# Pool-engine start-up fills and their ordering in a two-layer pre-norm GNN kernel written in raw Bass

A Trainium2 kernel in raw Bass, reviewed for correctness before it was run.

## The reference

~~~python
import numpy as np
import jax
import jax.numpy as jnp
def _softmax(x, axis=-1):
    return jax.nn.softmax(x, axis=axis)
def _gelu(x):
    return jax.nn.gelu(x, approximate=True)
def _silu(x):
    return jax.nn.silu(x)
def _sigmoid(x):
    return jax.nn.sigmoid(x)
def _layernorm(x, axis=-1, eps=1e-05):
    m = jnp.mean(x, axis=axis, keepdims=True)
    v = jnp.var(x, axis=axis, keepdims=True)
    return (x - m) / jnp.sqrt(v + eps)
def _scatter_add(tgt, idx, src, axis=0):
    return tgt.at[idx].add(src)
def _segment_sum(src, seg, n):
    return jax.ops.segment_sum(src, seg, n)
kernel_name = 'mk_gnn_preln_d2_gnn_r8_4fd009'
def setup_inputs(seed: int=0):
    np.random.seed(seed)
    _w = jnp.asarray
    def _rec_inputs():
        import jax
        import jax.numpy as jnp
        _gk = jax.random.key(seed)
        x = -0.0002117 + 1 * jax.random.normal(jax.random.fold_in(_gk, 1), (1250, 512), jnp.float32)
        _s = jax.random.randint(jax.random.fold_in(_gk, 2), (20000,), 0, 1250, jnp.int32)
        _d = jax.random.randint(jax.random.fold_in(_gk, 3), (20000,), 0, 1250, jnp.int32)
        _loop = jnp.arange(1250, dtype=jnp.int32)
        src = jnp.concatenate([_s, _d, _loop])
        dst = jnp.concatenate([_d, _s, _loop])
        _o = jnp.argsort(dst, stable=True)
        src = src[_o]
        dst = dst[_o]
        edge_attr_512 = -8.16379e-05 + 0.999858 * jax.random.normal(jax.random.fold_in(_gk, 12), (41250, 512), jnp.float32)
        return (x, src, dst, edge_attr_512)
    x, src, dst, edge_attr_512 = _rec_inputs()
    def _L0_gnn_setup():
        import jax, jax.numpy as jnp
        import numpy as np
        N_NODES = 6250
        N_EDGES = 50000
        IN_DIM = 512
        OUT_DIM = 512
        key = jax.random.key(seed)
        k1, k2, k3, k4 = jax.random.split(key, 4)
        x = jax.random.normal(k1, (N_NODES, IN_DIM), dtype=jnp.float32)
        edge_index = jax.random.randint(k2, (2, N_EDGES), 0, N_NODES, dtype=jnp.int64)
        W = jax.random.normal(k3, (OUT_DIM, IN_DIM), dtype=jnp.float32) / np.sqrt(IN_DIM)
        b = jax.random.normal(k4, (OUT_DIM,), dtype=jnp.float32) * 0.01
        return {'x': x, 'edge_index': edge_index, 'W': W, 'b': b}
    _L0_gnn_all = _L0_gnn_setup()
    _L0_gnn_in = {k: v for k, v in _L0_gnn_all.items() if k in ('W', 'b')}
    del _L0_gnn_all
    def _L1_gnn_setup():
        import jax, jax.numpy as jnp
        import numpy as np
        N_NODES = 2500
        N_EDGES = 25000
        N_SEG = 16
        EXTENT = 32
        N_PATHS = 64
        OP_SIZE = N_SEG * EXTENT
        key = jax.random.key(seed)
        k1, k2, k3, k4, k5, k6 = jax.random.split(key, 6)
        x_nodes = jax.random.normal(k1, (N_NODES, OP_SIZE), dtype=jnp.float32)
        x_edges = jax.random.normal(k2, (N_EDGES, OP_SIZE), dtype=jnp.float32)
        path_coeffs = jax.random.normal(k3, (N_PATHS,), dtype=jnp.float32)
        src = jax.random.randint(k4, (N_EDGES,), 0, N_NODES, dtype=jnp.int64)
        dst = jax.random.randint(k5, (N_EDGES,), 0, N_NODES, dtype=jnp.int64)
        path_indices = jax.random.randint(k6, (N_PATHS, 3), 0, N_SEG, dtype=jnp.int64)
        return {'x_nodes': x_nodes, 'x_edges': x_edges, 'path_coeffs': path_coeffs, 'src': src, 'dst': dst, 'path_indices': path_indices}
    _L1_gnn_all = _L1_gnn_setup()
    _L1_gnn_in = {k: v for k, v in _L1_gnn_all.items() if k in ('path_coeffs', 'path_indices')}
    del _L1_gnn_all
    return {'x': x, 'src': src, 'dst': dst, 'edge_attr_512': edge_attr_512, 'L0_gnn_W': _L0_gnn_in['W'], 'L0_gnn_b': _L0_gnn_in['b'], 'L1_gnn_path_coeffs': _L1_gnn_in['path_coeffs'], 'L1_gnn_path_indices': _L1_gnn_in['path_indices']}
def reference(x, src, dst, edge_attr_512, L0_gnn_W, L0_gnn_b, L1_gnn_path_coeffs, L1_gnn_path_indices):
    import jax
    import jax.numpy as jnp
    def _L0_gnn_ref(x, edge_index, W, b):
        import jax, jax.numpy as jnp
        import numpy as np
        N_NODES = 6250
        N_EDGES = 50000
        IN_DIM = 512
        OUT_DIM = 512
        n = x.shape[0]
        loops = jnp.arange(n, dtype=edge_index.dtype)
        row = jnp.concatenate([edge_index[0], loops])
        col = jnp.concatenate([edge_index[1], loops])
        deg = jax.ops.segment_sum(jnp.ones(row.shape[0], dtype=x.dtype), row, num_segments=n)
        dis = jax.lax.rsqrt(deg)
        norm = dis[row] * dis[col]
        h = x @ W.T + b
        out = jax.ops.segment_sum(norm[:, None] * h[row], col, num_segments=n)
        return jax.nn.relu(out)
    def _L1_gnn_ref(x_nodes, x_edges, path_coeffs, src, dst, path_indices):
        import jax, jax.numpy as jnp
        import numpy as np
        N_NODES = 2500
        N_EDGES = 25000
        N_SEG = 16
        EXTENT = 32
        N_PATHS = 64
        OP_SIZE = N_SEG * EXTENT
        n_nodes = x_nodes.shape[0]
        x1 = x_nodes[src].reshape(-1, N_SEG, EXTENT)
        x2 = x_edges.reshape(-1, N_SEG, EXTENT)
        i1, i2, i3 = (path_indices[:, 0], path_indices[:, 1], path_indices[:, 2])
        contrib = path_coeffs[None, :, None] * x1[:, i1, :] * x2[:, i2, :]
        edge_out = jnp.zeros((x2.shape[0], N_SEG, EXTENT), x_nodes.dtype).at[:, i3, :].add(contrib)
        out = jnp.zeros((n_nodes, OP_SIZE), x_nodes.dtype).at[dst].add(edge_out.reshape(-1, OP_SIZE))
        return out
    edge_index = jnp.stack([src, dst])
    h = jnp.maximum(_layernorm(x, axis=-1), 0.0)
    x = x + _L0_gnn_ref(h, edge_index, L0_gnn_W, L0_gnn_b)
    h = jnp.maximum(_layernorm(x, axis=-1), 0.0)
    x = x + _L1_gnn_ref(h, edge_attr_512, L1_gnn_path_coeffs, src, dst, L1_gnn_path_indices)
    return x
_drawn_inputs = setup_inputs
def setup_inputs(seed=0):
    import zlib
    import numpy as np
    out = dict(_drawn_inputs(seed))
    spreads = {}
    factors = {'L0_gnn_b': 7.841}
    for name, (base, spread) in spreads.items():
        noise = np.random.default_rng([zlib.crc32(name.encode()), seed]).standard_normal(out[name].shape)
        drawn = base * np.exp(spread * noise) if base else spread * noise
        out[name] = jnp.asarray(drawn.astype(out[name].dtype))
    for name, factor in factors.items():
        out[name] = (out[name] * factor).astype(out[name].dtype)
    return out
~~~

## The kernel before

This version failed with a data race:

~~~text
RaceCondition: Serialization hazard (Pool instruction with Q7 core 0 writing SBUF partitions 96-111 then Pool instruction with Q7 core 6 writing SBUF partitions 96-111): the earlier instruction is Pool instruction #5 and engine Pool is only synchronized with Pool instructions through #4 when the current instruction issues; two Q7 cores both reading, or both writing, the same 16 SBUF partitions at the same time can corrupt data and hang the Pool engine (seen on trn2 hardware). Make the Pool engine wait for the earlier instruction's completion before it issues the current one.
Earlier instruction:
I-177 :  PL Memset out=[dt.float32@x1_mem_set+1484288:[[15360, 32], [1, 512]]] mode=Const constant=0  update:S[pads_set]++1
Current instruction:
I-178 :  PL Memset out=[dt.int32@x1_mem_set+12512:[[15360, 128], [1, 330]]] mode=Const constant=8192  update:S[pads_set]++1
~~~

~~~python
import concourse.bass as bass
from concourse import mybir
from contextlib import ExitStack
def gnn_layers_kernel(nc, x, src, dst, edge_attr, W, bias, coeffs, paths, out):
    fp32, bf16, fp16 = mybir.dt.float32, mybir.dt.bfloat16, mybir.dt.float16
    i32, i16, u32 = mybir.dt.int32, mybir.dt.int16, mybir.dt.uint32
    ALU, ACT, AX = mybir.AluOpType, mybir.ActivationFunctionType, mybir.AxisListType
    ds = bass.ds
    P = 128
    N, D = x.shape
    E = edge_attr.shape[0]
    NP = coeffs.shape[0]
    U = 32
    EPS = 1e-5
    C = -(-N // P)
    LAST = N - (C - 1) * P
    K = D // P
    T = 15
    TI = 2 * T
    ITEMS = -(-E // (P * TI))
    FULL = E // (P * T)
    TAIL = (E - FULL * P * T) // T
    assert FULL == 2 * ITEMS - 1 and FULL * P * T + TAIL * T == E
    COLS = ITEMS * TI
    WINDOWS = N // P + 2
    G = 4
    PG = NP // G
    TURN = 2 * G
    RING = 6
    CW = C * P
    AW = CW + P
    NOWHERE = 8192
    BANK = 512
    src_full = src[0:FULL * P * T].rearrange("(b p t) -> p b t", p=P, t=T)
    dst_full = dst[0:FULL * P * T].rearrange("(b p t) -> p b t", p=P, t=T)
    src_tail = src[FULL * P * T:E].rearrange("(p t) -> p t", t=T)
    dst_tail = dst[FULL * P * T:E].rearrange("(p t) -> p t", t=T)
    edge_full = edge_attr[0:FULL * P * T, :].rearrange("(b p t) d -> p b (t d)", p=P, t=T)
    edge_tail = edge_attr[FULL * P * T:E, :].rearrange("(p t) d -> p (t d)", t=T)
    h2_dram = nc.dram_tensor("h2_rows", (N, D), fp32).ap()
    ctx = ExitStack()
    with ctx:
        def sb(name, shape, dt):
            return ctx.enter_context(nc.sbuf_tensor(name, shape, dt))
        def sem(name):
            return ctx.enter_context(nc.semaphore(name))
        x1_mem = sb("x1_mem", [P, 2 * T * D], fp32)
        x2_mem = sb("x2_mem", [P, 2 * T * D], fp32)
        q_mem = sb("q_mem", [P, 2 * T * PG * U], fp32)
        hot_mem = sb("hot_mem", [P, 2 * T * P], fp32)
        x1 = [x1_mem[:, j * T * D:(j + 1) * T * D].rearrange("p (t d) -> p t d", d=D) for j in range(2)]
        x2 = [x2_mem[:, j * T * D:(j + 1) * T * D].rearrange("p (t d) -> p t d", d=D) for j in range(2)]
        q = [q_mem[:, s * T * PG * U:(s + 1) * T * PG * U].rearrange("p (t n u) -> p t n u", n=PG, u=U)
             for s in range(2)]
        hot = [hot_mem[:, j * T * P:(j + 1) * T * P].rearrange("p (t n) -> p t n", n=P) for j in range(2)]
        class Carve:
            def __init__(self, mem):
                self.mem, self.at = mem, 0
            def take(self, words):
                self.at += words
                return self.mem[:, self.at - words:self.at]
        in_x2, in_x1, in_q, in_hot = Carve(x2_mem), Carve(x1_mem), Carve(q_mem), Carve(hot_mem)
        h1T = in_x2.take(K * CW).rearrange("p (k n) -> p k n", k=K)
        w_rows = in_x2.take(K * D).rearrange("p (k n) -> p k n", k=K)
        wT = in_x2.take(K * D).rearrange("p (k n) -> p k n", k=K)
        h1 = in_x2.take(2 * D).rearrange("p (s n) -> p s n", s=2)
        src_hot = in_x2.take(RING * CW // 2).bitcast(bf16).rearrange("p (r n) -> p r n", r=RING)
        dst_hot = in_x2.take(RING * P // 2).bitcast(bf16).rearrange("p (r n) -> p r n", r=RING)
        iota_h = in_x2.take(CW // 2).bitcast(fp16)
        ident = in_x2.take(P)
        hw = in_x1.take(C * D).rearrange("p (c n) -> p c n", c=C)
        xs = in_x1.take(C * D).rearrange("p (c n) -> p c n", c=C)
        counts = in_x1.take(CW)
        src_f = in_x1.take(COLS)
        rel0 = in_x1.take(TI)
        bias_b = in_x1.take(D)
        stats = in_x1.take(C * 6).rearrange("p (c n) -> p c n", c=C)
        mv = in_x1.take(C * 2).rearrange("p (c n) -> p c n", c=C)
        rstd = in_x1.take(C)
        shift = in_x1.take(C)
        deg = in_x1.take(C)
        dis = in_x1.take(C)
        dst_i = in_x1.take(COLS).bitcast(i32)
        span = in_x1.take(2 * ITEMS)
        span_all = in_x1.take(2 * ITEMS)
        tmp_c = in_x1.take(COLS)
        countsT = in_q.take(C * AW).rearrange("p (c n) -> p c n", c=C)
        iota_i = hot_mem[:, 0:CW].bitcast(i32)
        y = in_hot.take(2 * D).rearrange("p (s n) -> p s n", s=2)
        h2 = in_hot.take(2 * D).rearrange("p (s n) -> p s n", s=2)
        stats2 = in_hot.take(6)
        mv2 = in_hot.take(2)
        rs2 = in_hot.take(2 * 2).rearrange("p (s n) -> p s n", s=2)
        dst_f = sb("dst_f", [P, COLS], fp32)
        src_i = sb("src_i", [P, COLS], i32)
        src_now = sb("src_now", [P, 2, T], i32)
        iota_f = sb("iota_f", [P, P], fp32)
        base_f = sb("base_f", [P, ITEMS], fp32)
        bases = sb("bases", [P, ITEMS, WINDOWS], fp32)
        meta = sb("meta", [P, 2 * ITEMS], i32)
        coef = sb("coef", [P, NP], fp32)
        path_i = sb("path_i", [1, NP * 3], i32)
        i12 = sb("i12", [1, NP, 2], i16)
        i3 = sb("i3", [1, NP], i16)
        rel1 = sb("rel1", [P, 2, T], fp32)
        S = sb("S", [P, 2, PG * U], fp32)
        acc = sb("acc", [P, D], fp32)
        ps = [ctx.enter_context(nc.psum_tensor(f"ps{i}", [P, BANK], fp32)) for i in range(8)]
        x_in, idx_in, w_in, small_in = sem("x_in"), sem("idx_in"), sem("w_in"), sem("small_in")
        pads_set, iota_done, ident_done = sem("pads_set"), sem("iota_done"), sem("ident_done")
        consts_ready, zeros_set, countsT_init = sem("consts_ready"), sem("zeros_set"), sem("countsT_init")
        span_ready, span_reduced, meta_ready = sem("span_ready"), sem("span_reduced"), sem("meta_ready")
        v_chain, a_chain, g_chain = sem("v_chain"), sem("a_chain"), sem("g_chain")
        var_ready, root_ready = sem("var_ready"), sem("root_ready")
        norm_ready, h1_ready, h1_transposed = sem("norm_ready"), sem("h1_ready"), sem("h1_transposed")
        h1T_ready, w_transposed, wT_ready = sem("h1T_ready"), sem("w_transposed"), sem("wT_ready")
        hw_summed, hw_ready = sem("hw_summed"), sem("hw_ready")
        hots_ready, hots_used = sem("hots_ready"), sem("hots_used")
        counted, counts_saved = sem("counted"), sem("counts_saved")
        counts_transposed, counts_added = sem("counts_transposed"), sem("counts_added")
        g_ready, agg_summed, y_ready = sem("g_ready"), sem("agg_summed"), sem("y_ready")
        xs_ready, h2_ready = sem("xs_ready"), sem("h2_ready")
        h2_stored, xs_stored, pad_stored = sem("h2_stored"), sem("xs_stored"), sem("pad_stored")
        x1_in = [sem(f"x1_in{j}") for j in range(2)]
        x2_in = [sem(f"x2_in{j}") for j in range(2)]
        multiplied, summed = sem("multiplied"), sem("summed")
        hot_ready, saved, s_free = sem("hot_ready"), sem("saved"), sem("s_free")
        idx_copied, out_added = sem("idx_copied"), sem("out_added")
        pool_steps = sem("pool_steps")
        def group(turn, s):
            return turn * TURN + TURN + s + 1
        def group_before(turn, s):
            return turn * TURN + s + 1
        def turns(eng, first, body):
            with eng.Fori(0, ITEMS) as item:
                one_item(eng, item, first, body)
        def one_item(eng, item, count, body):
            base = eng.value_load(meta[0:1, ds(item, 1)], min_val=0, max_val=N - 1)
            far = eng.value_load(meta[0:1, ds(item + ITEMS, 1)], min_val=0, max_val=N - 1)
            with eng.Fori(0, (far >> 7) + 1) as window:
                turn = eng.snap(count, min_val=0, max_val=ITEMS * WINDOWS - 1)
                body(item, window, turn, base)
                eng.reg_add(count, count, 1)
        def counter(eng, name):
            r = eng.alloc_register(name)
            eng.reg_mov(r, 0)
            return r
        block = ctx.enter_context(nc.Block())
        @block.sync
        def _(sp):
            sp.wait_ge(pads_set, 3)
            sp.dma_start(xs[:, 0:C - 1, :], x[0:(C - 1) * P, :].rearrange("(c p) d -> p c d", p=P)).then_inc(x_in, 16)
            sp.dma_start(xs[0:LAST, C - 1, :], x[(C - 1) * P:N, :]).then_inc(x_in, 16)
            sp.dma_start(w_rows, W.rearrange("(k p) d -> p k d", p=P)).then_inc(w_in, 16)
            sp.dma_start(bias_b, bias.rearrange("(a n) -> a n", a=1).broadcast_to([P, D])).then_inc(small_in, 16)
            sp.dma_start(coef[:, :], coeffs.rearrange("(a n) -> a n", a=1).broadcast_to([P, NP])).then_inc(small_in, 16)
            sp.dma_start(path_i[:, :], paths.rearrange("(a n) c -> a (n c)", a=1)).then_inc(small_in, 16)
            sp.wait_ge(meta_ready, 1)
            turn_count = counter(sp, "sp_turn")
            def load(j, turn, tail, b):
                sp.wait_ge(multiplied, group_before(turn, j * G + G - 1))
                if tail:
                    sp.dma_start(x2_mem[0:TAIL, j * T * D:(j + 1) * T * D], edge_tail).then_inc(x2_in[j], 16)
                else:
                    sp.dma_start(x2_mem[:, j * T * D:(j + 1) * T * D], edge_full[:, ds(b, 1), :].rearrange("p b n -> p (b n)")).then_inc(x2_in[j], 16)
            def body(item, window, turn, base):
                for j in range(2):
                    load(j, turn, False, item * 2 + j)
            def body_last(item, window, turn, base):
                load(0, turn, False, item * 2)
                load(1, turn, True, None)
            sp.wait_ge(g_ready, 1)
            with sp.Fori(0, ITEMS - 1) as item:
                one_item(sp, item, turn_count, body)
            one_item(sp, ITEMS - 1, turn_count, body_last)
        @block.gpsimd
        def _(pool):
            nc.gpsimd.memset(xs[96:P, C - 1, :], 0.0).then_inc(pads_set, 1)
            nc.gpsimd.memset(dst_i, NOWHERE).then_inc(pads_set, 1)
            nc.gpsimd.memset(src_i[:, :], 0).then_inc(pads_set, 1)
            nc.gpsimd.iota(iota_i, pattern=[[1, CW]], base=0, channel_multiplier=0).then_inc(iota_done, 1)
            nc.gpsimd.memset(ident, 0.0).then_inc(g_chain, 1)
            pool.wait_ge(g_chain, 1)
            nc.gpsimd.affine_select(out=ident, in_=ident, compare_op=ALU.not_equal, fill=1.0, base=0,
                                    pattern=[[-1, P]], channel_multiplier=1).then_inc(ident_done, 1)
            nc.gpsimd.memset(acc[:, :], 0.0).then_inc(zeros_set, 1)
            nc.gpsimd.memset(counts, 0.0).then_inc(zeros_set, 1)
            pool.wait_ge(span_ready, 1)
            nc.gpsimd.partition_all_reduce(span_all, span, P, bass.bass_isa.ReduceOp.max).then_inc(span_reduced, 1)
            nc.gpsimd.memset(countsT, 0.0).then_inc(g_chain, 1)
            pool.wait_ge(g_chain, 2)
            pool.wait_ge(ident_done, 1)
            for c in range(C):
                nc.gpsimd.tensor_copy(countsT[:, c, c * P:(c + 1) * P], ident).then_inc(countsT_init, 1)
            pool.wait_ge(zeros_set, 1)
            pool.dma_start(out[N:N + P, :], acc[:, :]).then_inc(pad_stored, 16)
            pool.wait_ge(meta_ready, 1)
            pool.wait_ge(h2_stored, 16 * C)
            pool.wait_ge(xs_stored, 16 * C)
            pool.wait_ge(pad_stored, 16)
            pool.sem_inc(s_free, 2)
            turn_count = counter(pool, "pool_turn")
            row_reg = counter(pool, "pool_row")
            i3_regs = [pool.alloc_register(f"i3_{n}") for n in range(PG)]
            def mix(turn):
                pool.wait_ge(out_added, turn * 16)
                pool.sem_inc(pool_steps, 1)
                nc.gpsimd.memset(acc[:, :], 0.0).then_inc(g_chain, 1)
                for g in range(G):
                    pool.load(i3_regs, i3[0:1, g * PG:(g + 1) * PG])
                    pool.wait_ge(saved, turn * G + g + 1)
                    for n in range(PG):
                        to = pool.snap(i3_regs[n], min_val=0, max_val=D - U)
                        last = nc.gpsimd.tensor_tensor(acc[:, ds(to, U)], acc[:, ds(to, U)],
                                                       S[:, g % 2, n * U:(n + 1) * U], ALU.add)
                    last.then_inc(s_free, 1)
                pool.wait_ge(s_free, turn * G + G + 2)
                row = pool.snap(row_reg, min_val=0, max_val=N - 1)
                pool.dma_start(out[ds(row, P), :], acc[:, :], accum_op=ALU.add).then_inc(out_added, 16)
            def body(item, window, turn, base):
                for j in range(2):
                    pool.wait_ge(multiplied, group_before(turn, j * G + G - 1))
                    nc.gpsimd.tensor_copy(src_now[:, j, :], src_i[:, ds((item * 2 + j) * T, T)]).then_inc(idx_copied, 1)
                    pool.wait_ge(idx_copied, turn * 2 + j + 1)
                    pool.sem_inc(pool_steps, 1)
                    for t in range(T):
                        pool.indirect_dma_start(x1[j][:, t, :], None, h2_dram[:, :],
                                                bass.IndirectOffsetOnAxis(ap=src_now[:, j, t:t + 1].bitcast(u32), axis=0)
                                                ).then_inc(x1_in[j], 16)
                mix(turn)
                pool.reg_mov(row_reg, base + window * P)
            turns(pool, turn_count, body)
            mix(pool.snap(turn_count, min_val=1, max_val=ITEMS * WINDOWS))
            pool.wait_ge(out_added, pool.snap(turn_count, min_val=1, max_val=ITEMS * WINDOWS) * 16 + 16)
        @block.vector
        def _(dve):
            chain = [0]
            def link(ins):
                chain[0] += 1
                ins.then_inc(v_chain, 1)
                dve.wait_ge(v_chain, chain[0])
            dve.wait_ge(iota_done, 1)
            nc.vector.tensor_copy(iota_h, iota_i).then_inc(consts_ready, 1)
            nc.vector.tensor_copy(iota_f[:, :], iota_i[:, 0:P]).then_inc(consts_ready, 1)
            dve.wait_ge(idx_in, 64)
            nc.vector.tensor_copy(src_f, src_i[:, :])
            link(nc.vector.tensor_copy(dst_f[:, :], dst_i))
            link(nc.vector.tensor_scalar(tmp_c, dst_f[:, :], -1.0, None, ALU.mult))
            nc.vector.tensor_reduce(span[:, 0:ITEMS], tmp_c.rearrange("p (i t) -> p i t", t=TI), AX.X, ALU.max)
            link(nc.vector.tensor_scalar(dst_i.bitcast(fp32), dst_f[:, :], float(NOWHERE), None, ALU.is_lt))
            link(nc.vector.tensor_tensor(tmp_c, dst_i.bitcast(fp32), dst_f[:, :], ALU.mult))
            nc.vector.tensor_reduce(span[:, ITEMS:2 * ITEMS], tmp_c.rearrange("p (i t) -> p i t", t=TI), AX.X,
                                    ALU.max).then_inc(span_ready, 1)
            dve.wait_ge(span_reduced, 1)
            link(nc.vector.tensor_scalar(base_f[:, :], span_all[:, 0:ITEMS], -1.0, None, ALU.mult))
            for k in range(WINDOWS):
                nc.vector.tensor_scalar(bases[:, :, k], base_f[:, :], float(k * P), None, ALU.add)
            link(nc.vector.tensor_tensor(tmp_c[:, 0:ITEMS], span_all[:, ITEMS:2 * ITEMS], base_f[:, :], ALU.subtract))
            link(nc.vector.tensor_copy(meta[:, 0:ITEMS], base_f[:, :]))
            nc.vector.tensor_copy(meta[:, ITEMS:2 * ITEMS], tmp_c[:, 0:ITEMS]).then_inc(meta_ready, 1)
            dve.wait_ge(x_in, 32)
            for c in range(C):
                last = nc.vector.bn_stats(stats[:, c, :], xs[:, c, :])
            link(last)
            for c in range(C):
                last = nc.vector.bn_aggr(mv[:, c, :], stats[:, c, :])
            link(last)
            nc.vector.tensor_scalar(rstd, mv[:, :, 1], EPS, None, ALU.add).then_inc(var_ready, 1)
            dve.wait_ge(root_ready, 1)
            link(nc.vector.reciprocal(rstd, rstd))
            link(nc.vector.tensor_tensor(shift, mv[:, :, 0], rstd, ALU.mult))
            nc.vector.tensor_scalar(shift, shift, -1.0, None, ALU.mult).then_inc(norm_ready, 1)
            dve.wait_ge(small_in, 48)
            pv = path_i[:, :].rearrange("a (n c) -> a n c", c=3)
            nc.vector.tensor_scalar(i12[:, :, :], pv[:, :, 0:2], U, None, ALU.mult)
            link(nc.vector.tensor_scalar(i3[:, :], pv[:, :, 2], U, None, ALU.mult))
            for k in range(K):
                dve.wait_ge(w_transposed, k + 1)
                nc.vector.tensor_copy(wT[:, k, :], ps[2 + k % 2][:, :]).then_inc(wT_ready, 1)
            for c in range(C + 1):
                if c < C:
                    dve.wait_ge(h1_transposed, c + 1)
                    nc.vector.tensor_copy(h1T[:, :, c * P:(c + 1) * P],
                                          ps[c % 2][:, :].rearrange("p (k n) -> p k n", k=K)).then_inc(h1T_ready, 1)
                if c:
                    dve.wait_ge(hw_summed, c)
                    nc.vector.tensor_tensor(hw[:, c - 1, :], ps[4 + (c - 1) % 2][:, :], bias_b, ALU.add).then_inc(hw_ready, 1)
            dve.wait_ge(consts_ready, 2)
            dve.wait_ge(countsT_init, C)
            turn_count = counter(dve, "dve_turn0")
            row_reg = counter(dve, "dve_row")
            chained = chain[0]
            def add_counts(turn):
                dve.wait_ge(counts_transposed, turn + 1)
                row = dve.snap(row_reg, min_val=0, max_val=N - 1)
                for b in range(3):
                    n = min(4, C - 4 * b)
                    to = countsT[:, 4 * b:4 * b + n, ds(row, P)]
                    last = nc.vector.tensor_tensor(to, ps[3 + b][:, 0:n * P].rearrange("p (c n) -> p c n", n=P), to, ALU.add)
                last.then_inc(counts_added, 1)
            def count_body(item, window, turn, base):
                nc.vector.tensor_scalar(rel0, dst_f[:, ds(item * TI, TI)],
                                        bases[:, ds(item, 1), ds(window, 1)].rearrange("p a b -> p (a b)"),
                                        None, ALU.subtract).then_inc(v_chain, 1)
                dve.wait_ge(v_chain, turn + (chained + 1))
                for t in range(TI):
                    dve.wait_ge(hots_used, turn * TI + (t + 1))
                    nc.vector.tensor_scalar(dst_hot[:, t % RING, :], iota_h[:, 0:P], rel0[:, t:t + 1], None, ALU.is_equal)
                    nc.vector.tensor_scalar(src_hot[:, t % RING, :], iota_h, src_f[:, ds(item * TI + t, 1)], None,
                                            ALU.is_equal).then_inc(hots_ready, 1)
                    if t == RING:
                        add_counts(turn)
                dve.reg_mov(row_reg, base + window * P)
            turns(dve, turn_count, count_body)
            add_counts(dve.snap(turn_count, min_val=1, max_val=ITEMS * WINDOWS))
            dve.wait_ge(counts_added, dve.snap(turn_count, min_val=1, max_val=ITEMS * WINDOWS) + 1)
            dve.wait_ge(hw_ready, C)
            nc.vector.tensor_reduce(deg, countsT, AX.X, ALU.add).then_inc(g_ready, 1)
            dve.wait_ge(g_ready, 1)
            nc.vector.tensor_scalar(dis, deg, 1.0, None, ALU.mult).then_inc(var_ready, 1)
            dve.wait_ge(root_ready, 2)
            nc.vector.reciprocal(dis, dis).then_inc(g_ready, 1)
            dve.wait_ge(g_ready, 2)
            for c in range(C):
                nc.vector.tensor_scalar(hw[:, c, :], hw[:, c, :], dis[:, c:c + 1], None, ALU.mult).then_inc(g_ready, 1)
            for c in range(C):
                dve.wait_ge(y_ready, c + 1)
                nc.vector.tensor_tensor(xs[:, c, :], xs[:, c, :], y[:, c % 2, :], ALU.add).then_inc(xs_ready, 1)
                dve.wait_ge(xs_ready, 5 * c + 1)
                nc.vector.bn_stats(stats2, xs[:, c, :]).then_inc(xs_ready, 1)
                dve.wait_ge(xs_ready, 5 * c + 2)
                nc.vector.bn_aggr(mv2, stats2).then_inc(xs_ready, 1)
                dve.wait_ge(xs_ready, 5 * c + 3)
                if c >= 2:
                    dve.wait_ge(h2_ready, c - 1)
                nc.vector.tensor_scalar(rs2[:, c % 2, 0:1], mv2[:, 1:2], EPS, None, ALU.add).then_inc(var_ready, 1)
                dve.wait_ge(root_ready, c + 3)
                nc.vector.reciprocal(rs2[:, c % 2, 0:1], rs2[:, c % 2, 0:1]).then_inc(xs_ready, 1)
                dve.wait_ge(xs_ready, 5 * c + 4)
                nc.vector.tensor_scalar(rs2[:, c % 2, 1:2], mv2[:, 0:1], rs2[:, c % 2, 0:1], -1.0, ALU.mult,
                                        ALU.mult).then_inc(xs_ready, 1)
            dve.sem_inc(multiplied, TURN)
            turn_count = counter(dve, "dve_turn1")
            regs = [dve.alloc_register(f"i12_{n}") for n in range(PG)]
            def product_body(item, window, turn, base):
                for j in range(2):
                    for g in range(G):
                        s = j * G + g
                        for half in range(2):
                            p0 = g * PG + half * (PG // 2)
                            dve.load(regs, i12[0:1, p0:p0 + PG // 2, :].rearrange("a n c -> a (n c)"))
                            if g == 0 and half == 0:
                                dve.wait_ge(x1_in[j], turn * (16 * T) + 16 * T)
                                dve.wait_ge(x2_in[j], turn * 16 + 16)
                            if half == 0:
                                dve.wait_ge(summed, group(turn, s - 2))
                            for n in range(PG // 2):
                                a = dve.snap(regs[2 * n], min_val=0, max_val=D - U)
                                b = dve.snap(regs[2 * n + 1], min_val=0, max_val=D - U)
                                last = nc.vector.scalar_tensor_tensor(
                                    out=q[s % 2][:, :, half * (PG // 2) + n, :], in0=x1[j][:, :, ds(a, U)],
                                    scalar=coef[:, p0 + n:p0 + n + 1], in1=x2[j][:, :, ds(b, U)],
                                    op0=ALU.mult, op1=ALU.mult)
                        last.then_inc(multiplied, 1)
            turns(dve, turn_count, product_body)
        @block.scalar
        def _(act):
            act.wait_ge(pads_set, 3)
            act.dma_start(src_i[:, 0:FULL * T].rearrange("p (b t) -> p b t", t=T), src_full).then_inc(idx_in, 16)
            act.dma_start(dst_i[:, 0:FULL * T].rearrange("p (b t) -> p b t", t=T), dst_full).then_inc(idx_in, 16)
            act.dma_start(src_i[0:TAIL, FULL * T:COLS], src_tail).then_inc(idx_in, 16)
            act.dma_start(dst_i[0:TAIL, FULL * T:COLS], dst_tail).then_inc(idx_in, 16)
            act.wait_ge(x_in, 32)
            act.wait_ge(var_ready, 1)
            nc.scalar.activation(rstd, rstd, ACT.Sqrt).then_inc(root_ready, 1)
            act.wait_ge(norm_ready, 1)
            for c in range(C):
                if c >= 2:
                    act.wait_ge(h1_transposed, c - 1)
                nc.scalar.activation(h1[:, c % 2, :], xs[:, c, :], ACT.Relu, bias=shift[:, c:c + 1],
                                     scale=rstd[:, c:c + 1]).then_inc(h1_ready, 1)
            act.wait_ge(meta_ready, 1)
            act.wait_ge(zeros_set, 2)
            turn_count = counter(act, "act_turn0")
            def save_body(item, window, turn, base):
                act.wait_ge(counts_transposed, turn + 1)
                act.wait_ge(counted, turn + 1)
                for b in range(3):
                    n = min(BANK, N - BANK * b)
                    nc.scalar.activation(counts[:, BANK * b:BANK * b + n], ps[b][:, 0:n], ACT.Copy).then_inc(counts_saved, 1)
            turns(act, turn_count, save_body)
            act.wait_ge(var_ready, 2)
            nc.scalar.activation(dis, dis, ACT.Sqrt).then_inc(root_ready, 1)
            act.wait_ge(g_ready, 2 + C)
            for c in range(C):
                rows = P if c < C - 1 else LAST
                act.wait_ge(agg_summed, c + 1)
                nc.scalar.activation(y[:, c % 2, :], ps[6 + c % 2][:, :], ACT.Relu, scale=dis[:, c:c + 1]).then_inc(y_ready, 1)
                act.wait_ge(var_ready, c + 3)
                nc.scalar.activation(rs2[:, c % 2, 0:1], rs2[:, c % 2, 0:1], ACT.Sqrt).then_inc(root_ready, 1)
                act.wait_ge(xs_ready, 5 * c + 5)
                if c >= 2:
                    act.wait_ge(h2_stored, 16 * (c - 1))
                nc.scalar.activation(h2[:, c % 2, :], xs[:, c, :], ACT.Relu, bias=rs2[:, c % 2, 1:2],
                                     scale=rs2[:, c % 2, 0:1]).then_inc(h2_ready, 1)
                act.dma_start(out[c * P:c * P + rows, :], xs[0:rows, c, :]).then_inc(xs_stored, 16)
                act.wait_ge(h2_ready, c + 1)
                act.dma_start(h2_dram[c * P:c * P + rows, :], h2[0:rows, c % 2, :]).then_inc(h2_stored, 16)
            act.wait_ge(h2_stored, 16 * C)
            turn_count = counter(act, "act_turn1")
            def one_hots(j, item, window, turn):
                act.wait_ge(summed, group_before(turn, j * G + G - 1))
                nc.scalar.activation(rel1[:, j, :], dst_f[:, ds((item * 2 + j) * T, T)], ACT.Identity, scale=-1.0,
                                     bias=bases[:, ds(item, 1), ds(window, 1)].rearrange("p a b -> p (a b)")).then_inc(a_chain, 1)
                act.wait_ge(a_chain, turn * 4 + 2 * j + 1)
                for t in range(T):
                    last = nc.scalar.activation(hot[j][:, t, :], iota_f[:, :], ACT.Abs, bias=rel1[:, j, t:t + 1])
                last.then_inc(a_chain, 1)
                act.wait_ge(a_chain, turn * 4 + 2 * j + 2)
                nc.scalar.activation(hot[j], hot[j], ACT.Relu, scale=-1.0, bias=1.0).then_inc(hot_ready, 1)
            def save(turn):
                for g in range(G):
                    act.wait_ge(summed, group_before(turn, G + g))
                    act.wait_ge(s_free, turn * G + g + 1)
                    nc.scalar.activation(S[:, g % 2, :], ps[g][:, :], ACT.Copy).then_inc(saved, 1)
            def act_body(item, window, turn, base):
                one_hots(0, item, window, turn)
                save(turn)
                one_hots(1, item, window, turn)
            turns(act, turn_count, act_body)
            save(act.snap(turn_count, min_val=1, max_val=ITEMS * WINDOWS))
        @block.tensor
        def _(pe):
            pe.wait_ge(ident_done, 1)
            pe.wait_ge(w_in, 16)
            for k in range(K):
                if k >= 2:
                    pe.wait_ge(wT_ready, k - 1)
                for o in range(K):
                    last = nc.tensor.transpose(ps[2 + k % 2][:, o * P:(o + 1) * P], w_rows[:, o, k * P:(k + 1) * P], ident)
                last.then_inc(w_transposed, 1)
            pe.wait_ge(wT_ready, K)
            for c in range(C + 1):
                if c < C:
                    pe.wait_ge(h1_ready, c + 1)
                    if c >= 2:
                        pe.wait_ge(h1T_ready, c - 1)
                    for k in range(K):
                        last = nc.tensor.transpose(ps[c % 2][:, k * P:(k + 1) * P], h1[:, c % 2, k * P:(k + 1) * P], ident)
                    last.then_inc(h1_transposed, 1)
                if c:
                    e = c - 1
                    pe.wait_ge(h1T_ready, c)
                    if e >= 2:
                        pe.wait_ge(hw_ready, e - 1)
                    for k in range(K):
                        last = nc.tensor.matmul(ps[4 + e % 2][:, :], h1T[:, k, e * P:(e + 1) * P], wT[:, k, :],
                                                start=(k == 0), stop=(k == K - 1))
                    last.then_inc(hw_summed, 1)
            pe.wait_ge(meta_ready, 1)
            pe.wait_ge(hw_ready, C)
            pe.wait_ge(zeros_set, 2)
            pe.sem_inc(hots_used, RING)
            pe.sem_inc(counts_added, 1)
            turn_count = counter(pe, "pe_turn0")
            def transpose_counts(turn):
                pe.wait_ge(counts_added, turn + 1)
                for c in range(C):
                    last = nc.tensor.transpose(ps[3 + c // 4][:, (c % 4) * P:(c % 4 + 1) * P],
                                               counts[:, c * P:(c + 1) * P], ident)
                last.then_inc(counts_transposed, 1)
            def count_body(item, window, turn, base):
                pe.wait_ge(counts_saved, turn * 3)
                for t in range(TI):
                    pe.wait_ge(hots_ready, turn * TI + (t + 1))
                    for b in range(3):
                        n = min(BANK, N - BANK * b)
                        last = nc.tensor.matmul(ps[b][:, 0:n], dst_hot[:, t % RING, :],
                                                src_hot[:, t % RING, BANK * b:BANK * b + n],
                                                start=(t == 0), stop=(t == TI - 1))
                    last.then_inc(hots_used, 1)
                    if t == RING - 1:
                        transpose_counts(turn)
                pe.nop().then_inc(counted, 1)
            turns(pe, turn_count, count_body)
            pe.wait_ge(counts_saved, pe.snap(turn_count, min_val=1, max_val=ITEMS * WINDOWS) * 3)
            transpose_counts(pe.snap(turn_count, min_val=1, max_val=ITEMS * WINDOWS))
            pe.wait_ge(g_ready, 2 + C)
            for c in range(C):
                if c >= 2:
                    pe.wait_ge(y_ready, c - 1)
                for m in range(C):
                    last = nc.tensor.matmul(ps[6 + c % 2][:, :], countsT[:, m, c * P:(c + 1) * P], hw[:, m, :],
                                            start=(m == 0), stop=(m == C - 1))
                last.then_inc(agg_summed, 1)
            turn_count = counter(pe, "pe_turn1")
            pe.wait_ge(zeros_set, 1)
            for g in range(G):
                last = nc.tensor.matmul(ps[g][:, :], acc[:, 0:P], acc[:, :], start=True, stop=True)
            last.then_inc(summed, TURN)
            def sum_body(item, window, turn, base):
                for j in range(2):
                    pe.wait_ge(hot_ready, turn * 2 + j + 1)
                    for g in range(G):
                        s = j * G + g
                        pe.wait_ge(multiplied, group(turn, s))
                        if j == 0:
                            pe.wait_ge(saved, turn * G + g + 1)
                        for t in range(T):
                            last = nc.tensor.matmul(ps[g][:, :], hot[j][:, t, :],
                                                    q[s % 2][:, t, :, :].rearrange("p n u -> p (n u)"),
                                                    start=(j == 0 and t == 0), stop=(j == 1 and t == T - 1))
                        last.then_inc(summed, 1)
            turns(pe, turn_count, sum_body)
_INS = ["x", "src", "dst", "edge_attr_512", "L0_gnn_W", "L0_gnn_b", "L1_gnn_path_coeffs", "L1_gnn_path_indices"]
def kernel(**inputs):
    import numpy as _np
    import concourse.bacc as _bacc
    from concourse import mybir as _mybir
    from concourse.bass_utils import run_bass_kernel_spmd as _run
    nc = _bacc.Bacc("TRN2", target_bir_lowering=False, num_devices=1)
    arrays, args = {}, []
    for name in _INS:
        a = _np.ascontiguousarray(inputs[name])
        arrays[f"in_{name}"] = a
        args.append(nc.dram_tensor(f"in_{name}", a.shape, _mybir.dt.from_np(a.dtype), kind="ExternalInput").ap())
    n, d = arrays["in_x"].shape
    args.append(nc.dram_tensor("out_0", (n + 128, d), _mybir.dt.float32, kind="ExternalOutput").ap())
    gnn_layers_kernel(nc, *args)
    r = _run(nc, [arrays], core_ids=[0])
    return r.results[0]["out_0"][:n]
~~~

## The change

The kernel runs a GCN layer and then a path-indexed edge tensor product over 1250 nodes and 41250 sorted edges, with hand-placed semaphores on all five engines. At start-up the Pool engine fills the padding rows of `xs` and the index tables before the loads overwrite the real part. The change makes Pool wait for the 32-partition fill of `xs` before the full-height fills that follow. Two Q7 cores then no longer write partitions 96-111 at once.

~~~diff
--- before.py
+++ after.py
@@ -175,8 +175,9 @@
             one_item(sp, ITEMS - 1, turn_count, body_last)
         @block.gpsimd
         def _(pool):
             nc.gpsimd.memset(xs[96:P, C - 1, :], 0.0).then_inc(pads_set, 1)
+            pool.wait_ge(pads_set, 1)
             nc.gpsimd.memset(dst_i, NOWHERE).then_inc(pads_set, 1)
             nc.gpsimd.memset(src_i[:, :], 0).then_inc(pads_set, 1)
             nc.gpsimd.iota(iota_i, pattern=[[1, CW]], base=0, channel_multiplier=0).then_inc(iota_done, 1)
             nc.gpsimd.memset(ident, 0.0).then_inc(g_chain, 1)
~~~

## The check

The check is the build for the chip, then a run in the instruction-level simulator with its race detector on. The run must end, and the outputs must be finite and agree with the reference within bounds. The ways it can end:

A. it passes
B. a data race: two accesses to the same memory (SBUF, PSUM or DRAM) that nothing orders, a PSUM bank conflict among them
C. a semaphore race: a wait that different increments can meet, or an increment or clear that is not ordered with a wait and can change what the wait sees
D. deadlock or hang: instructions wait on each other for ever, whether the build finds the cycle, the simulator stops, or the run times out
E. NaN or inf turns up in an output or on the way
F. wrong values: finite, but they differ from the reference by more than the check allows
G. a read of memory that was never written or still holds another tile's data, or an access out of bounds
H. the build refuses the kernel: no space, an operand or instruction that the hardware rules do not allow, or a check of the builder such as low-precision accumulation
I. the chip stops the program with an error

## The review, before the run

**The changed lines.** `xs[96:P, C - 1, :]` spans 32 partitions from 96, and the old report shows Q7 core 0 writing 96-111. `pool.wait_ge(pads_set, 1)` can be met only by that memset, since the other two increments are issued later. SP and ACT still wait for 3. The later Pool fills, copies and adds cover 128 partitions, so each core keeps its own 16. The reported hazard is closed, and everything after Pool instruction #5 must now stand on its own.

**Sizes.** C=10, LAST=98, ITEMS=11, FULL=21, TAIL=62, COLS=330. The carves reach 13216, 15232 and 14080 of 15360 words. SBUF use is about 211 KB per partition of about 213 KB.

**Checked and found safe**
- `idx_in` 64, `x_in` 32, `small_in` 48 and `w_in` 16 each wait for every DMA on the semaphore.
- The `h1`, `h1T` and `hw` slots and banks 0-5 are held by `h1_transposed`, `h1T_ready`, `hw_ready` and `wT_ready`.
- The six-deep hot ring waits for `turn * TI + t + 1` with six credits, so slot reuse is right.
- `counts_added` has two incrementing engines. DVE's first increment follows PE's `sem_inc` through `counts_transposed`.
- `xs_ready` gets 5 per chunk. `var_ready` and `root_ready` match at c+3, and `g_ready` reaches 2+C.
- In the edge phase `multiplied` and `summed` start at 8 and gain 8 per turn. `s_free` starts at 2 and gains 4. No cycle of waits was found.
- The stale tail rows of `x2` are finite and meet zero one-hots, because the pad destination is 8192.
- Output rows reach 1249+127, inside the 1378 allocated.
- The algebra holds: both sets of self loops, the degree over `src`, the windows, and the one-turn delay in `mix`.
- The `acc` chain in `mix` stays within the same cores, so the reported hazard does not arise there.

**Doubtful: `counted`.** `pe.nop().then_inc(counted, 1)` is what tells ACT that `ps[0..2]` are complete. `counts_transposed` covers only t ≤ 5, so the matmuls of t = 6..29 rest on the nop. The PSUM page of the Trainium skill says a nop runs on the sequencer, and its increment can fire while a matmul is in flight. If the detector models that, `nc.scalar.activation(counts[...], ps[b][:, 0:n], ACT.Copy)` is unordered with PE's writes in turn 0. `hots_used`, attached to the last matmul, would have been the sound signal.

**Doubtful: `h2_stored`.** At c=2 ACT waits for `16 * (c - 1)` = 16 while stores 0 and 1 are both outstanding on that semaphore. The DMA page of the Trainium skill warns that the later transfer's engine completions can fill the earlier one's count. `h2[:, 0, :]` may then be overwritten while store 0 still reads it. This could be reported as a semaphore race, or as a data race on `h2`.

**Doubtful: `acc` at the start of the edge phase.** PE zeroes four banks with `nc.tensor.matmul(ps[g][:, :], acc[:, 0:P], acc[:, :], ...)`, after its last aggregation matmul, and signals `summed`.

Pool's first `mix` runs `nc.gpsimd.memset(acc[:, :], 0.0)` behind `out_added >= 0`, which is no wait. Its earlier waits after the start-up are `meta_ready`, `h2_stored`, `xs_stored`, `pad_stored`, `multiplied >= 4` and `>= 8`, and `idx_copied`, which Pool itself raises.

The store chain reaches PE only through `agg_summed` = 10, before those four matmuls. `multiplied` is met by `dve.sem_inc(multiplied, TURN)`, and DVE has not yet waited on `summed`. `saved`, which would carry PE's progress, is awaited after the memset.

So Pool's write of `acc` and PE's read of it have no ordering edge. Both values are zero, so the numbers survive, but a happens-before detector does not look at values.

**Least trust.** The first `memset(acc)` in `mix` against PE's bank-zeroing matmuls deserves the least trust. The nop signal is close behind and would trip earlier.

Chances: A 0.18, B 0.56, C 0.15, D 0.03, E 0.01, F 0.03, G 0.02, H 0.01, I 0.01.

Forecast: B

## The result

The version failed with a data race.

~~~text
PsumBankConflict: PSUM bank conflict (core 0): Activation READ(ps0) and the earlier PE WRITE(ps0) both use PSUM bank 0, partitions 0-31, and nothing orders them: the earlier instruction is PE instruction #194 and engine Activation is only synchronized with PE instructions through #178. Two engines may not access one 2048-byte PSUM bank within the same 32-partition quadrant at the same time, reads included and whether or not their bytes overlap (here partitions 0-127 on PE and 0-127 on Activation): the bank is one single-ported RAM per partition and the hardware does not arbitrate. On trn2 the NEFF runs to completion and NRT reports TRAINIUM_NC_ERROR_TYPE_PSUM_COLLISION (NRT_EXEC_COMPLETED_WITH_ERR, code 1004), a colliding read can return corrupted data and a colliding Activation or DVE write is mostly dropped; measured for every pairing of a PE write, an Activation read or write and a DVE read or write in one block, clean across quadrants and across banks. Order the two with a semaphore wait, or put them on different banks. (neuron-cc's scheduler fences such pairs, in a pass concourse does not run; Tile serializes the accesses to each PSUM bank.)
Prior Instruction I-4867 :  PE Matmult wait:S[hots_ready]>=R[PE_tmp_4864] out=[dt.float32@ps0_set:[[512, 128], [1, 512]]] in=[dt.bfloat16@x2_mem_set+26880:[[30720, 128], [1, 512]], dt.bfloat16@x2_mem_set+28800:[[30720, 128], [1, 128]]] start_tensor_calc=False stop_tensor_calc=True tile_size=(128, 128) tile_position=(0, 0) 
Current Instruction I-4191 : ACT Activation wait:S[counted]>=R[Activation_tmp_4187] out=[dt.float32@x1_mem_set+10240:[[15360, 128], [1, 512]]] in=[dt.float32@ps0_set:[[512, 128], [1, 512]], 0, 1, 0] func=ActivationFunctionType.Copy  update:S[counts_saved]++1
~~~

## The repair

A later version passed the same check. Against the failing version:

~~~diff
--- before.py
+++ after.py
@@ -13,6 +13,7 @@
     U = 32
     EPS = 1e-5
     C = -(-N // P)
+    assert C % 2 == 0
     LAST = N - (C - 1) * P
     K = D // P
     T = 15
@@ -116,16 +117,18 @@
         h1T_ready, w_transposed, wT_ready = sem("h1T_ready"), sem("w_transposed"), sem("wT_ready")
         hw_summed, hw_ready = sem("hw_summed"), sem("hw_ready")
         hots_ready, hots_used = sem("hots_ready"), sem("hots_used")
-        counted, counts_saved = sem("counted"), sem("counts_saved")
+        counts_saved = sem("counts_saved")
         counts_transposed, counts_added = sem("counts_transposed"), sem("counts_added")
         g_ready, agg_summed, y_ready = sem("g_ready"), sem("agg_summed"), sem("y_ready")
         xs_ready, h2_ready = sem("xs_ready"), sem("h2_ready")
-        h2_stored, xs_stored, pad_stored = sem("h2_stored"), sem("xs_stored"), sem("pad_stored")
+        h2_stored = [sem(f"h2_stored{i}") for i in range(2)]
+        xs_stored, pad_stored = sem("xs_stored"), sem("pad_stored")
         x1_in = [sem(f"x1_in{j}") for j in range(2)]
         x2_in = [sem(f"x2_in{j}") for j in range(2)]
         multiplied, summed = sem("multiplied"), sem("summed")
         hot_ready, saved, s_free = sem("hot_ready"), sem("saved"), sem("s_free")
         idx_copied, out_added = sem("idx_copied"), sem("out_added")
+        mixed = sem("mixed")
         pool_steps = sem("pool_steps")
         def group(turn, s):
             return turn * TURN + TURN + s + 1
@@ -196,9 +199,11 @@
             pool.wait_ge(zeros_set, 1)
             pool.dma_start(out[N:N + P, :], acc[:, :]).then_inc(pad_stored, 16)
             pool.wait_ge(meta_ready, 1)
-            pool.wait_ge(h2_stored, 16 * C)
+            for i in range(2):
+                pool.wait_ge(h2_stored[i], 16 * (C // 2))
             pool.wait_ge(xs_stored, 16 * C)
             pool.wait_ge(pad_stored, 16)
+            pool.wait_ge(summed, TURN)
             pool.sem_inc(s_free, 2)
             turn_count = counter(pool, "pool_turn")
             row_reg = counter(pool, "pool_row")
@@ -206,16 +211,19 @@
             def mix(turn):
                 pool.wait_ge(out_added, turn * 16)
                 pool.sem_inc(pool_steps, 1)
-                nc.gpsimd.memset(acc[:, :], 0.0).then_inc(g_chain, 1)
+                pool.sem_clear(mixed)
+                nc.gpsimd.memset(acc[:, :], 0.0).then_inc(mixed, 1)
                 for g in range(G):
                     pool.load(i3_regs, i3[0:1, g * PG:(g + 1) * PG])
                     pool.wait_ge(saved, turn * G + g + 1)
+                    pool.sem_inc(pool_steps, 1)
                     for n in range(PG):
                         to = pool.snap(i3_regs[n], min_val=0, max_val=D - U)
-                        last = nc.gpsimd.tensor_tensor(acc[:, ds(to, U)], acc[:, ds(to, U)],
-                                                       S[:, g % 2, n * U:(n + 1) * U], ALU.add)
-                    last.then_inc(s_free, 1)
-                pool.wait_ge(s_free, turn * G + G + 2)
+                        pool.wait_ge(mixed, g * PG + n + 1)
+                        nc.gpsimd.tensor_tensor(acc[:, ds(to, U)], acc[:, ds(to, U)],
+                                                S[:, g % 2, n * U:(n + 1) * U], ALU.add).then_inc(mixed, 1)
+                    pool.wait_ge(mixed, g * PG + PG + 1)
+                    pool.sem_inc(s_free, 1)
                 row = pool.snap(row_reg, min_val=0, max_val=N - 1)
                 pool.dma_start(out[ds(row, P), :], acc[:, :], accum_op=ALU.add).then_inc(out_added, 16)
             def body(item, window, turn, base):
@@ -300,6 +308,7 @@
                     last = nc.vector.tensor_tensor(to, ps[3 + b][:, 0:n * P].rearrange("p (c n) -> p c n", n=P), to, ALU.add)
                 last.then_inc(counts_added, 1)
             def count_body(item, window, turn, base):
+                dve.wait_ge(hots_ready, turn * TI)
                 nc.vector.tensor_scalar(rel0, dst_f[:, ds(item * TI, TI)],
                                         bases[:, ds(item, 1), ds(window, 1)].rearrange("p a b -> p (a b)"),
                                         None, ALU.subtract).then_inc(v_chain, 1)
@@ -314,7 +323,7 @@
                 dve.reg_mov(row_reg, base + window * P)
             turns(dve, turn_count, count_body)
             add_counts(dve.snap(turn_count, min_val=1, max_val=ITEMS * WINDOWS))
-            dve.wait_ge(counts_added, dve.snap(turn_count, min_val=1, max_val=ITEMS * WINDOWS) + 1)
+            dve.wait_ge(counts_added, dve.snap(turn_count, min_val=1, max_val=ITEMS * WINDOWS) + 2)
             dve.wait_ge(hw_ready, C)
             nc.vector.tensor_reduce(deg, countsT, AX.X, ALU.add).then_inc(g_ready, 1)
             dve.wait_ge(g_ready, 1)
@@ -385,7 +394,7 @@
             turn_count = counter(act, "act_turn0")
             def save_body(item, window, turn, base):
                 act.wait_ge(counts_transposed, turn + 1)
-                act.wait_ge(counted, turn + 1)
+                act.wait_ge(hots_used, turn * TI + (RING + TI))
                 for b in range(3):
                     n = min(BANK, N - BANK * b)
                     nc.scalar.activation(counts[:, BANK * b:BANK * b + n], ps[b][:, 0:n], ACT.Copy).then_inc(counts_saved, 1)
@@ -401,13 +410,14 @@
                 nc.scalar.activation(rs2[:, c % 2, 0:1], rs2[:, c % 2, 0:1], ACT.Sqrt).then_inc(root_ready, 1)
                 act.wait_ge(xs_ready, 5 * c + 5)
                 if c >= 2:
-                    act.wait_ge(h2_stored, 16 * (c - 1))
+                    act.wait_ge(h2_stored[c % 2], 16 * (c // 2))
                 nc.scalar.activation(h2[:, c % 2, :], xs[:, c, :], ACT.Relu, bias=rs2[:, c % 2, 1:2],
                                      scale=rs2[:, c % 2, 0:1]).then_inc(h2_ready, 1)
                 act.dma_start(out[c * P:c * P + rows, :], xs[0:rows, c, :]).then_inc(xs_stored, 16)
                 act.wait_ge(h2_ready, c + 1)
-                act.dma_start(h2_dram[c * P:c * P + rows, :], h2[0:rows, c % 2, :]).then_inc(h2_stored, 16)
-            act.wait_ge(h2_stored, 16 * C)
+                act.dma_start(h2_dram[c * P:c * P + rows, :], h2[0:rows, c % 2, :]).then_inc(h2_stored[c % 2], 16)
+            for i in range(2):
+                act.wait_ge(h2_stored[i], 16 * (C // 2))
             turn_count = counter(act, "act_turn1")
             def one_hots(j, item, window, turn):
                 act.wait_ge(summed, group_before(turn, j * G + G - 1))
@@ -482,7 +492,6 @@
                     last.then_inc(hots_used, 1)
                     if t == RING - 1:
                         transpose_counts(turn)
-                pe.nop().then_inc(counted, 1)
             turns(pe, turn_count, count_body)
             pe.wait_ge(counts_saved, pe.snap(turn_count, min_val=1, max_val=ITEMS * WINDOWS) * 3)
             transpose_counts(pe.snap(turn_count, min_val=1, max_val=ITEMS * WINDOWS))
~~~

## Which parts matter

Each of these was run through the same check:

- only the part of the repair at lines 317 to 388 (from `dve.wait_ge(counts_added, dve.snap(turn_count, min_val=1, max_val=ITEM`) of the failing version: failed with a data race ("RaceCondition: Single-core race (core 0) / WRITE(x1_mem) without proper synchronization with prior op READ(x1_mem) which is DVE instruction #127, but this WRITE is only synchronized with DVE instructions through #126. / Prior Instruction I-1837 : DVE TensorScalarPtr wait:S[hots_used]>=R[DVE_tmp_1834] out=[dt.bfloat16@x2_mem_set+28160:[[30720, 128], [1, 128]]] in=[dt.float16@x2_mem_set+28928:[[30720, 128], [1, 128]], dt.float32@x1_mem_set+11874:[[15360, 128], [1, 1]]] op0=AluOpType.is_equal reverse0=False op1=AluOpType.bypass reverse1=False apply_transpos")
- the repair without its part at lines 16 to 119 (from `LAST = N - (C - 1) * P`) of the failing version: passed the check
- the repair without its part at lines 213 to 303 (from `for n in range(PG):`) of the failing version: failed with a data race ("RaceCondition: Single-core race (core 0) / WRITE(x1_mem) without proper synchronization with prior op READ(x1_mem) which is DVE instruction #127, but this WRITE is only synchronized with DVE instructions through #126. / Prior Instruction I-1841 : DVE TensorScalarPtr wait:S[hots_used]>=R[DVE_tmp_1838] out=[dt.bfloat16@x2_mem_set+28160:[[30720, 128], [1, 128]]] in=[dt.float16@x2_mem_set+28928:[[30720, 128], [1, 128]], dt.float32@x1_mem_set+11874:[[15360, 128], [1, 1]]] op0=AluOpType.is_equal reverse0=False op1=AluOpType.bypass reverse1=False apply_transpos")

## Why

**The fault.** In `count_body` on PE, the end of a turn is signalled by `pe.nop().then_inc(counted, 1)`. ACT's `save_body` trusts it with `act.wait_ge(counted, turn + 1)` and then copies `ps[0..2]` into `counts`. A nop is run by the sequencer, so with no wait or drain between, its increment does not show that the matmuls before it have completed. ACT's other wait, `counts_transposed`, is raised inside the turn after t = 5 and cannot cover the rest.

**The numbers in the message.** PE issues 16 weight transposes, then 40 transposes of `h1` and 40 `h1T` matmuls: 96. In turn 0, t = 0..5 add 18 matmuls (114) and `transpose_counts` adds 10 (124). Each later t adds 3.
- t = 29 is #194, #195 and #196. #194 is its b = 0 matmul into `ps0`, which agrees with `stop_tensor_calc=True` in the report.
- #178 = 124 + 54 is the last matmul of t = 23.

The bound #178 comes from the hot ring. PE's t = 29 matmul waits for `hots_ready` 30. DVE made that hot only after `hots_used >= 30`, which is RING's 6 credits plus the 24 matmul increments of t = 0..23. This is the ordering ACT inherits through `counted`. The matmuls of t = 24..29 have none, and the report names the last of them that wrote bank 0.

The added `pool.wait_ge(pads_set, 1)` is not the cause. It cleared the earlier Pool hazard, and the run then reached this fault, which the old text already held.

**What removes it.** In `save_body`, the repair waits with `act.wait_ge(hots_used, turn * TI + (RING + TI))`. In turn 0 that is 36 = 6 + 30. Only PE raises `hots_used`, and the 30th increment sits on the last matmul of t = 29. Matmuls complete in order, so all three banks are finished. The next turn cannot add to the count early, because PE first waits `counts_saved`. This is a cure.

The run with only lines 317 to 388 holds this wait and the `counts_added` change. With the nop still in place it reports a hazard on `rel0` instead of the PSUM conflict, but a report names the first fault reached, so the run may have stopped before ACT's copy. By the code the ACT wait removes the conflict; no run separates the two lines. Deleting the nop is cleanup. The `assert` and the removed declaration of `counted` are irrelevant: the repair without lines 16 to 119 passes.

**A second fault behind it.** That same run fails on `rel0`. `rel0` starts at word 11850, so the read at 11874 is t = 24, DVE #127. The next turn's write of `rel0` is ordered only through the ring, up to t = 23. The added `dve.wait_ge(hots_ready, turn * TI)` orders it. The repair without lines 213 to 303 lacks this wait and fails with the same hazard, so it is needed for a pass but not for the reported message.

**Not settled.** By the code, `counts_added` reaches 1 plus one per turn plus one final add, so a wait for turns + 1 let `tensor_reduce(deg, ...)` start before the last add had completed; the repair's + 2 fixes this. No run isolates it. The split of `h2_stored`, `pool.wait_ge(summed, TURN)` and the `mixed` chain have nothing to do with the reported conflict. Whether each is needed was not run alone.

## On a chip

It can do harm on the chip: the PSUM page of the Trainium skill says a nop's increment can fire while a matmul is in flight, and that a matmul write and a ScalarE read of one bank and quadrant at the same time end in error 1004 with possibly corrupted reads. Bad `counts` would then spoil the aggregation. Whether the two really overlap in this kernel's timing on hardware is not shown.

## The review in hindsight

The forecast of B was right, and the deciding step was the paragraph "Doubtful: `counted`", which named the nop, the ACT copy and the sound signal `hots_used` that the repair uses.

Its range was wider than the open one: "the matmuls of t = 6..29 rest on the nop". Through the nop ACT inherits the ring waits, which carry order up to t = 23, so only t = 24..29 were open.

The ranking was also off. "Least trust" went to the first `memset(acc)` in `mix`, although the same paragraph said the nop "would trip earlier".

At least two places were closed too soon. "so slot reuse is right" looked only at the hot slots and not at `rel0`, which the next turn rewrites behind no wait on the reads of t = 24..29. `counts_added` was checked for who increments it, but its final total was not compared with the last wait: turns + 2 against turns + 1.

## What to carry to other kernels

A completion signal belongs on the last matmul that writes the bank, on a later matmul or on a drain, not on a nop behind it with no wait or drain between; check every increment attached to a sequencer-only instruction. In a ring with credits, compute how far the waits really reach: unless another wait or an explicit drain covers them, the last RING steps stay unordered for buffers outside the ring touched at the turn's end, including small operands such as a per-turn scalar tile. When a change clears one reported race, review the rest as if it had never been run, since a report names only the first fault reached.
